# Storing the router weights to DRAM: the four copies per batch and the counts of their completion semaphore

A Trainium2 kernel in raw Bass, reviewed for correctness before it was run.

## The reference

~~~python
import numpy as np
import jax
import jax.numpy as jnp
def _softmax(x, axis=-1):
    return jax.nn.softmax(x, axis=axis)
def _gelu(x):
    return jax.nn.gelu(x, approximate=True)
def _silu(x):
    return jax.nn.silu(x)
def _sigmoid(x):
    return jax.nn.sigmoid(x)
def _layernorm(x, axis=-1, eps=1e-05):
    m = jnp.mean(x, axis=axis, keepdims=True)
    v = jnp.var(x, axis=axis, keepdims=True)
    return (x - m) / jnp.sqrt(v + eps)
def _scatter_add(tgt, idx, src, axis=0):
    return tgt.at[idx].add(src)
def _segment_sum(src, seg, n):
    return jax.ops.segment_sum(src, seg, n)
kernel_name = 'mk_decoder_preln_d1_seqx_r2_550fe2'
def setup_inputs(seed: int=0):
    np.random.seed(seed)
    _w = jnp.asarray
    def _rec_inputs():
        import jax
        import jax.numpy as jnp
        _rk = jax.random.key(seed)
        x = -0.0002928 + 1 * jax.random.normal(jax.random.fold_in(_rk, 1), (16, 224, 512), jnp.float32)
        _lenS = 224 - jax.random.randint(jax.random.fold_in(_rk, 7), (16,), 0, max(1, 224 // 4) + 1, jnp.int32)
        _lenS2 = 750 - jax.random.randint(jax.random.fold_in(_rk, 8), (16,), 0, max(1, 750 // 4) + 1, jnp.int32)
        _ctx_512P = jax.random.normal(jax.random.fold_in(_rk, 11), (16, 16, 256), jnp.float32)
        _ctx_512c = jax.random.dirichlet(jax.random.fold_in(_rk, 511), 0.3 * jnp.ones((16,), jnp.float32), (16, 750))
        _ctx_512t = jnp.einsum('bsk,bkd->bsd', _ctx_512c, _ctx_512P)
        _ctx_512t = _ctx_512t * jax.lax.rsqrt(jnp.mean(jnp.square(_ctx_512t)) + 1e-12) * 0.953939
        ctx_512 = -0.000514642 + 1.00011 * (_ctx_512t + 0.3 * jax.random.normal(jax.random.fold_in(_rk, 611), (16, 750, 256), jnp.float32))
        return (x, ctx_512)
    x, ctx_512 = _rec_inputs()
    def _L0_attn_setup():
        import jax, jax.numpy as jnp
        import numpy as np
        D_MODEL = 512
        RANK = 128
        INIT_ALPHA = 0.5
        key = jax.random.key(seed)
        ks = jax.random.split(key, 12)
        D, R = (D_MODEL, RANK)
        s = 0.02
        return {'x': jax.random.normal(ks[0], (4, 1024, D), dtype=jnp.float32), 'Wq': jax.random.normal(ks[1], (D, D), dtype=jnp.float32) * s, 'Wk': jax.random.normal(ks[2], (D, D), dtype=jnp.float32) * s, 'Wo': jax.random.normal(ks[3], (D, D), dtype=jnp.float32) * s, 'U_b': jax.random.normal(ks[4], (D, R), dtype=jnp.float32) * s, 'V_b': jax.random.normal(ks[5], (D, R), dtype=jnp.float32) * s, 'W_b': jax.random.normal(ks[6], (D, R), dtype=jnp.float32) * s, 'bias_b': jnp.zeros((D,), dtype=jnp.float32), 'U_t': jax.random.normal(ks[7], (D, R), dtype=jnp.float32) * s, 'V_t': jax.random.normal(ks[8], (D, R), dtype=jnp.float32) * s, 'W_t': jax.random.normal(ks[9], (D, R), dtype=jnp.float32) * s, 'X_t': jax.random.normal(ks[10], (D, R), dtype=jnp.float32) * s, 'bias_t': jnp.zeros((D,), dtype=jnp.float32), 'alpha': jnp.asarray(INIT_ALPHA, dtype=jnp.float32)}
    _L0_attn_all = _L0_attn_setup()
    _L0_attn_in = {k: v for k, v in _L0_attn_all.items() if k in ('Wq', 'Wk', 'Wo', 'U_b', 'V_b', 'W_b', 'bias_b', 'U_t', 'V_t', 'W_t', 'X_t', 'bias_t', 'alpha')}
    del _L0_attn_all
    def _L0_xattn_setup():
        import jax, jax.numpy as jnp
        import numpy as np
        DIM = 512
        LATENT_DIM = 256
        NUM_HEADS = 16
        HEAD_DIM = DIM // NUM_HEADS
        SCALE = HEAD_DIM ** (-0.5)
        key = jax.random.key(seed)
        k1, k2, k3, k4, k5 = jax.random.split(key, 5)
        B, xN, zN = (2, 1024, 1024)
        x = jax.random.normal(k1, (B, xN, DIM), dtype=jnp.float32)
        z = jax.random.normal(k2, (B, zN, LATENT_DIM), dtype=jnp.float32)
        Wq = jax.random.normal(k3, (DIM, DIM), dtype=jnp.float32) * DIM ** (-0.5)
        Wkv = jax.random.normal(k4, (2 * DIM, LATENT_DIM), dtype=jnp.float32) * LATENT_DIM ** (-0.5)
        Wo = jax.random.normal(k5, (DIM, DIM), dtype=jnp.float32) * DIM ** (-0.5)
        return {'x': x, 'z': z, 'Wq': Wq, 'Wkv': Wkv, 'Wo': Wo}
    _L0_xattn_all = _L0_xattn_setup()
    _L0_xattn_in = {k: v for k, v in _L0_xattn_all.items() if k in ('Wq', 'Wkv', 'Wo')}
    del _L0_xattn_all
    def _L0_ffn_setup():
        import jax, jax.numpy as jnp
        import numpy as np
        B, S, D, E, H, K = (64, 1024, 512, 32, 2048, 8)
        key = jax.random.key(seed)
        k0, k1, k2, k3 = jax.random.split(key, 4)
        x = jax.random.normal(k0, (B, S, D), jnp.float32)
        gate_w = jax.random.normal(k1, (E, D), jnp.float32) * (1.0 / np.sqrt(D))
        gate_b = jnp.zeros((E,), jnp.float32)
        w1 = jax.random.normal(k2, (E, D + 1, H), jnp.float32) * (1.0 / np.sqrt(D + 1))
        w2 = jax.random.normal(k3, (E, H + 1, D), jnp.float32) * (1.0 / np.sqrt(H + 1))
        return {'x': x, 'gate_w': gate_w, 'gate_b': gate_b, 'w1': w1, 'w2': w2}
    _L0_ffn_all = _L0_ffn_setup()
    _L0_ffn_in = {k: v for k, v in _L0_ffn_all.items() if k in ('gate_w', 'gate_b', 'w1', 'w2')}
    del _L0_ffn_all
    return {'x': x, 'ctx_512': ctx_512, 'L0_attn_Wq': _L0_attn_in['Wq'], 'L0_attn_Wk': _L0_attn_in['Wk'], 'L0_attn_Wo': _L0_attn_in['Wo'], 'L0_attn_U_b': _L0_attn_in['U_b'], 'L0_attn_V_b': _L0_attn_in['V_b'], 'L0_attn_W_b': _L0_attn_in['W_b'], 'L0_attn_bias_b': _L0_attn_in['bias_b'], 'L0_attn_U_t': _L0_attn_in['U_t'], 'L0_attn_V_t': _L0_attn_in['V_t'], 'L0_attn_W_t': _L0_attn_in['W_t'], 'L0_attn_X_t': _L0_attn_in['X_t'], 'L0_attn_bias_t': _L0_attn_in['bias_t'], 'L0_attn_alpha': _L0_attn_in['alpha'], 'L0_xattn_Wq': _L0_xattn_in['Wq'], 'L0_xattn_Wkv': _L0_xattn_in['Wkv'], 'L0_xattn_Wo': _L0_xattn_in['Wo'], 'L0_ffn_gate_w': _L0_ffn_in['gate_w'], 'L0_ffn_gate_b': _L0_ffn_in['gate_b'], 'L0_ffn_w1': _L0_ffn_in['w1'], 'L0_ffn_w2': _L0_ffn_in['w2']}
def reference(x, ctx_512, L0_attn_Wq, L0_attn_Wk, L0_attn_Wo, L0_attn_U_b, L0_attn_V_b, L0_attn_W_b, L0_attn_bias_b, L0_attn_U_t, L0_attn_V_t, L0_attn_W_t, L0_attn_X_t, L0_attn_bias_t, L0_attn_alpha, L0_xattn_Wq, L0_xattn_Wkv, L0_xattn_Wo, L0_ffn_gate_w, L0_ffn_gate_b, L0_ffn_w1, L0_ffn_w2):
    import jax
    import jax.numpy as jnp
    def _L0_attn_ref(x, Wq, Wk, Wo, U_b, V_b, W_b, bias_b, U_t, V_t, W_t, X_t, bias_t, alpha):
        import jax, jax.numpy as jnp
        import numpy as np
        D_MODEL = 512
        RANK = 128
        INIT_ALPHA = 0.5
        B, T, D = x.shape
        Q = x @ Wq.T
        K = x @ Wk.T
        counts = jnp.arange(1, T + 1, dtype=x.dtype)[None, :, None]
        Z = jnp.cumsum(x, axis=1) / counts
        a_b = Q @ V_b
        c_b = jnp.cumsum(K @ W_b, axis=1)
        bil = a_b * c_b @ U_b.T
        a_t = Q @ V_t
        c_t = jnp.cumsum(K @ W_t, axis=1)
        z_t = Z @ X_t
        tri = a_t * z_t * c_t @ U_t.T
        out = (bil + alpha * tri) / counts + (bias_b + alpha * bias_t)
        return out @ Wo.T
    def _L0_xattn_ref(x, z, Wq, Wkv, Wo):
        import jax, jax.numpy as jnp
        import numpy as np
        DIM = 512
        LATENT_DIM = 256
        NUM_HEADS = 16
        HEAD_DIM = DIM // NUM_HEADS
        SCALE = HEAD_DIM ** (-0.5)
        B, xN, _ = x.shape
        _, zN, _ = z.shape
        Q = (x @ Wq.T).reshape(B, xN, NUM_HEADS, HEAD_DIM)
        KV = (z @ Wkv.T).reshape(B, zN, 2, NUM_HEADS, HEAD_DIM)
        K = KV[:, :, 0]
        V = KV[:, :, 1]
        attn = jnp.einsum('bqhd,bkhd->bhqk', Q, K) * SCALE
        attn = jax.nn.softmax(attn, axis=-1)
        O = jnp.einsum('bhqk,bkhd->bqhd', attn, V).reshape(B, xN, DIM)
        return O @ Wo.T
    def _L0_ffn_ref(x, gate_w, gate_b, w1, w2):
        import jax, jax.numpy as jnp
        import numpy as np
        B, S, D, E, H, K = (64, 1024, 512, 32, 2048, 8)
        b, s, d = x.shape
        logits = jnp.einsum('bsd,ed->bse', x, gate_w) + gate_b
        probs = jax.nn.softmax(logits, axis=-2)
        vals_t, idx_t = jax.lax.top_k(probs.transpose(0, 2, 1), K)
        vals = vals_t.transpose(0, 2, 1)
        idx = idx_t.transpose(0, 2, 1)
        flat_idx = idx.reshape(b, K * E)
        tok = jnp.take_along_axis(x, flat_idx[:, :, None], axis=1)
        tok = tok.reshape(b, K, E, d)
        merged = jnp.einsum('bked,bke->bed', tok, vals)
        ones = jnp.ones(merged.shape[:-1] + (1,), merged.dtype)
        h = jnp.einsum('bei,eih->beh', jnp.concatenate([merged, ones], -1), w1)
        h = jax.nn.gelu(h, approximate=False)
        o = jnp.einsum('bej,ejo->beo', jnp.concatenate([h, ones], -1), w2)
        out_tok = jnp.einsum('beo,bke->bkeo', o, vals).reshape(b, K * E, d)
        out = jnp.zeros_like(x).at[jnp.arange(b)[:, None], flat_idx].add(out_tok)
        return out
    x = x + _L0_attn_ref(_layernorm(x, axis=-1), L0_attn_Wq, L0_attn_Wk, L0_attn_Wo, L0_attn_U_b, L0_attn_V_b, L0_attn_W_b, L0_attn_bias_b, L0_attn_U_t, L0_attn_V_t, L0_attn_W_t, L0_attn_X_t, L0_attn_bias_t, L0_attn_alpha)
    x = x + _L0_xattn_ref(_layernorm(x, axis=-1), ctx_512, L0_xattn_Wq, L0_xattn_Wkv, L0_xattn_Wo)
    x = x + _L0_ffn_ref(_layernorm(x, axis=-1), L0_ffn_gate_w, L0_ffn_gate_b, L0_ffn_w1, L0_ffn_w2)
    return x
_drawn_inputs = setup_inputs
def setup_inputs(seed=0):
    import zlib
    import numpy as np
    out = dict(_drawn_inputs(seed))
    spreads = {'L0_attn_bias_b': (0.0, 0.8), 'L0_attn_bias_t': (0.0, 2.0), 'L0_ffn_gate_b': (0.0, 0.8)}
    factors = {'L0_attn_Wq': 8.0,
     'L0_attn_Wk': 8.0,
     'L0_attn_U_b': 8.0,
     'L0_attn_V_b': 8.0,
     'L0_attn_W_b': 8.0,
     'L0_attn_U_t': 8.0,
     'L0_attn_V_t': 8.0,
     'L0_attn_W_t': 8.0,
     'L0_attn_X_t': 8.0,
     'ctx_512': 4.086,
     'L0_xattn_Wq': 8.0,
     'L0_xattn_Wkv': 3.671,
     'L0_xattn_Wo': 3.692,
     'L0_ffn_gate_w': 8.0,
     'L0_ffn_w1': 8.0,
     'L0_ffn_w2': 8.0}
    for name, (base, spread) in spreads.items():
        noise = np.random.default_rng([zlib.crc32(name.encode()), seed]).standard_normal(out[name].shape)
        drawn = base * np.exp(spread * noise) if base else spread * noise
        out[name] = jnp.asarray(drawn.astype(out[name].dtype))
    for name, factor in factors.items():
        out[name] = (out[name] * factor).astype(out[name].dtype)
    return out
~~~

## The kernel before

This version passed the check below.

Parts that the change does not touch are left out, as marked.

~~~python
from contextlib import ExitStack
import concourse.bass as bass
from concourse import mybir
F32 = mybir.dt.float32
F32R = mybir.dt.float32r
ALU = mybir.AluOpType
ACT = mybir.ActivationFunctionType
AX = mybir.AxisListType
P = 128
BANK = 512
TOPK = 8
EPS = 1e-5
NEG = -3.0e38
TIMETABLE = (
    [(0, s, j) for s, j in ((1, "v4"), (2, "v5"), (3, "q3"), (4, "k3.0"), (5, "k3.1"),
                            (6, "xt0"), (7, "xt1"), (9, "pa"), (11, "out0"), (13, "out1"),
                            (14, "pc"), (15, "pz"))]
    + [(1, s, j) for s, j in ((2, "mix0"), (3, "mix1"), (4, "ct0"), (5, "ct1"), (6, "ct2"),
                              (7, "ct3"), (8, "yt0"), (9, "yt1"), (11, "q0"), (12, "k0.0"),
                              (13, "k0.1"))]
    + [(2, s, j) for s, j in ((0, "rt0"), (1, "rt1"), (3, "gate"), (8, "q1"), (10, "k1.0"),
                              (11, "k1.1"), (13, "wt0"), (14, "wt1"))]
# ... lines 23 to 25 left out
NEXT = {"xt0", "xt1", "pa", "pc", "pz", "mix0", "mix1", "yt0", "yt1", "ct0", "ct1", "ct2", "ct3",
        "q0", "k0.0", "k0.1", "q1", "k1.0", "k1.1", "q2", "k2.0", "k2.1", "v0", "v1", "v2", "v3"}
PAST = {"out0", "out1", "rt0", "rt1", "gate", "wt0", "wt1", "merge", "mt"}
ORDER = [j for _, _, j in TIMETABLE]
STEPS = 16
UNIT_AT = 1
PV_AT = {6: 0, 10: 1}
LAST_PV_AT = 1
SUM_AT = {6: 0, 10: 1, 14: 2}
TURN_AT = 11
ROWS_AT = 13
LATE_AT = 2
MAXIMA = ((2, 2, 1, 0, 1, 2, 2, 2, 2, 1, 1), (1, 2, 0, 0, 2, 2, 2, 2, 2, 2, 1),
# ... lines 39 to 42 left out
def build(nc, x, ctx_in, aWq, aWk, aWo, U_b, V_b, W_b, bias_b, U_t, V_t, W_t, X_t, bias_t, alpha,
          xWq, xWkv, xWo, gate_w, gate_b, w1, w2, out):
    B, T, D = x.shape
    _, S, DC = ctx_in.shape
    R = V_b.shape[1]
    E, _, H = w1.shape
    NH = 16
    HD = D // NH
    SCALE = float(HD) ** -0.5
    KD, KC = D // P, DC // P
    TT = T // 2
    SK = 125
    NK = S // SK
    SC = (0, 376, S)
    G = KD
    LAST = B - 1
    assert T == 224 and NK * SK == S and R == P and G == 4 and 4 * HD == P and E == 32
    PRO = ["xt0", "xt1", "pa", "pc", "pz", "ct0", "ct1", "ct2", "ct3", "mix0", "mix1", "v0", "v1",
           "yt0", "yt1", "q0", "k0.0", "k0.1", "q1", "k1.0", "k1.1", "q2", "k2.0", "k2.1", "v2", "v3"]
    assert set(PRO) == NEXT and PRO[-2:] == ORDER[-2:]
    SEQ = {"pro": PRO, "first": [j for j in ORDER if j not in PAST], "mid": ORDER,
           "last": [j for j in ORDER if j not in NEXT], "tail": [j for j in ORDER if j in PAST]}
    N_PRO, N_FIRST, N_MID = len(PRO), len(SEQ["first"]), len(ORDER)
    BASE = {"pro": 0, "first": N_PRO, "mid": N_PRO + N_FIRST - N_MID,
# ... lines 67 to 88 left out
    with es:
        def sem(name):
            return es.enter_context(nc.semaphore(name))
        def sb(stack, name, shape, dt=F32):
            return stack.enter_context(nc.sbuf_tensor(name, shape, dt))
        bank = [es.enter_context(nc.psum_tensor(f"bank{i}", [P, BANK], F32)) for i in range(8)]
        router = nc.dram_tensor("router", [B, 4, E, T], F32).ap()
        o_parts = nc.dram_tensor("o_parts", [B, 4, E, D], F32).ap()
# ... lines 97 to 100 left out
        SLOTS = 8
        D1, H1 = KD * P, H
        HC = H // BANK
        HT = BANK // P
# ... lines 105 to 151 left out
        with ExitStack() as st:
# ... lines 153 to 176 left out
            loads = [("xq", n_xq[:], rows(xWq)), ("ao", n_ao[:], rows(aWo)),
# ... lines 178 to 185 left out
                     ("bt", bcol[:, 1, :], bias_t.rearrange("(k p) -> p k", p=P)),
                     ("al", al[:], alpha.to_broadcast((P, 1)))]
            loaded = {name: sem(f"loaded_{name}") for name, _, _ in loads}
            flips = []
# ... lines 190 to 199 left out
            NF = len(flips)
            N_SETUP = NF + 1 + 2 * KD + 2 + 1
            with nc.Block() as block:
# ... lines 203 to 297 left out
                def _(dve):
# ... lines 299 to 311 left out
                    dve.wait_ge(s_bias, 2)
                    nc.vector.tensor_copy(bwide[:], bmix[:].unsqueeze(2).to_broadcast([P, KD, TT])
                                          ).then_inc(s_bias, 1)
        def load_chunk(sp, e, q, slot):
            if q < 2:
                src = w1[bass.ds(e, 1), q * 2 * P:(q + 1) * 2 * P, :].rearrange(
                    "o (k p) n -> p (o k) n", p=P)
                dst = ring[:, slot, :].rearrange("p (k n) -> p k n", k=2)
                sp.dma_start(dst, src).then_inc(chunk_in[slot], 16)
                return
            t0 = (q - 2) * 2
            src = w2[bass.ds(e, 1), 0:H1, :].rearrange(
                "o (c t p) n -> p (o c) t n", t=HT, p=P)[:, :, t0:t0 + 2, :]
            dst = ring[:, slot, :].rearrange("p (c t n) -> p c t n", c=HC, t=2)
# ... lines 326 to 363 left out
        inv_sum = sb(lay, "inv_sum", [E, 1])
        weight = sb(lay, "weight", [P, T])
        expo = weight[0:E, :]
        weight_T = sb(lay, "weight_T", [TT, 2, E])
        merged = sb(lay, "merged", [P, D])
# ... lines 369 to 389 left out
        s_full1 = sem("s_full1")
        s_drained = sem("s_drained")
        q_max_ready = sem("q_max_ready")
        max_hi_ready = sem("max_hi_ready")
        max_ready = sem("max_ready")
        scores_ready = sem("scores_ready")
        probs_ready = sem("probs_ready")
        pv_done = sem("pv_done")
        keys_summed = sem("keys_summed")
        pool_chain = sem("pool_chain")
        den_done = sem("den_done")
        inv_ready = sem("inv_ready")
        o_ready = sem("o_ready")
        stats_done = sem("stats_done")
        agg_done = sem("agg_done")
        eps_done = sem("eps_done")
        rstd_done = sem("rstd_done")
        xh_ready = sem("xh_ready")
        xr_ready = sem("xr_ready")
        x_bias_ready = sem("x_bias_ready")
        x1_kept_ready = sem("x1_kept_ready")
        x2_stored = sem("x2_stored")
        top8_ready = sem("top8_ready")
        neg_ready = sem("neg_ready")
        router_chain = sem("router_chain")
        expo_ready = sem("expo_ready")
        weight_ready = sem("weight_ready")
        router_stored = sem("router_stored")
        constants = sem("constants")
        OUT = {"xt0": (xt_ready, 2, 0), "xt1": (xt_ready, 2, 1), "pa": (scanned, 3, 0),
               "pc": (scanned, 3, 1), "pz": (scanned, 3, 2), "mix0": (x1_ready, 2, 0),
               "mix1": (x1_ready, 2, 1), "yt0": (yt_ready, 2, 0), "yt1": (yt_ready, 2, 1),
               "out0": (x2_ready, 2, 0), "out1": (x2_ready, 2, 1), "rt0": (rt_ready, 2, 0),
               "rt1": (rt_ready, 2, 1), "gate": (logits_ready, 1, 0), "wt0": (wt_ready, 2, 0),
               "wt1": (wt_ready, 2, 1), "merge": (merged_ready, 1, 0), "mt": (mt_ready, 1, 0)}
        for i in range(4):
            OUT[f"ct{i}"] = (ctx_ready, 4, i)
            OUT[f"q{i}"] = (q_ready, 4, i)
            for c in range(2):
                OUT[f"k{i}.{c}"] = (k_ready, 8, 2 * i + c)
        for i in range(NK):
            OUT[f"v{i}"] = (v_ready, NK, i)
        def wait_out(eng, job, b):
            s, per, i = OUT[job]
            eng.wait_ge(s, b * per + (i + 1))
        def group_before(b, kt):
            return (kt - 1, b + 1) if kt else (G - 1, b)
        def isint(b):
            return isinstance(b, int)
        def jobs_at(kind, kt, s):
            return [j for g, st_, j in TIMETABLE if (g, st_) == (kt, s) and j in SEQ[kind]]
        def bank_of(job, kind):
            return bank[place(job, kind) % 2]
        def norm_no(which, kind, b):
            if kind == "first":
                return 2 + {0: 0, 1: 1}[which]
            if kind == "mid":
                return b * 3 + {0: 1, 1: 2, 2: 3}[which]
            if kind == "last":
                return LAST * 3 + 1
            return 3 * B - 1
        def chunk(c):
            return slice(SC[c], SC[c + 1])
        def batches(eng, step):
            step("pro", -1)
            step("first", 0)
            with eng.Fori(1, LAST) as b:
                step("mid", b)
            step("last", LAST)
            step("tail", LAST + 1)
        with nc.Block() as block:
            @block.sync
            def _(sp):
                def value(x):
                    return x if isint(x) else sp.snap(x)
                def load_x(b):
                    b = value(b)
                    sp.wait_ge(x1_ready, b * 2)
                    sp.dma_start(x_in[:], x[b, :, :].rearrange("(t p) d -> p t d", p=TT)
                                 if isint(b) else x[bass.ds(b, 1), :, :].rearrange(
                                     "o (t p) d -> p (o t) d", p=TT)).then_inc(x_loaded, 16)
                def load_ctx(b):
                    b = value(b)
                    sp.wait_ge(ctx_ready, b * 4)
                    sp.dma_start(ctx_nat[:], ctx_in[b, :, :].rearrange("(k p) d -> p k d", p=SK)
                                 if isint(b) else ctx_in[bass.ds(b, 1), :, :].rearrange(
                                     "o (k p) d -> p (o k) d", p=SK)).then_inc(ctx_loaded, 16)
                def stack(b, kt):
                    slot = kt
                    q_count = value(b * 4 + (kt + 1))
                    k_count = value(b * 8 + 2 * (kt + 1))
                    sp.wait_ge(q_ready, q_count)
                    for j in range(4):
                        src = slice(j * HD, (j + 1) * HD)
                        for r, part in enumerate((q_hi, q_hi, q_lo)):
                            sp.dma_start(q_st[slot][r * HD:(r + 1) * HD, j, :].bitcast(F32),
                                         part[src, :].bitcast(F32)).then_inc(q_stacked[slot], 16)
                    sp.wait_ge(k_ready, k_count)
                    for j in range(4):
                        src = slice(j * HD, (j + 1) * HD)
                        for r, part in enumerate((k_hi, k_lo, k_hi)):
                            sp.dma_start(k_st[slot][r * HD:(r + 1) * HD, j, :].bitcast(F32),
                                         part[src, :].bitcast(F32)).then_inc(k_stacked[slot], 16)
                def store(b):
                    sp.wait_ge(x2_ready, b * 2 + 2)
                    dst = out[b, :, :].rearrange("(t p) d -> p t d", p=TT) if isint(b) else \
                        out[bass.ds(b, 1), :, :].rearrange("o (t p) d -> p (o t) d", p=TT)
                    sp.dma_start(dst, x2[:]).then_inc(x2_stored, 16)
                def keep_weight(b):
                    sp.wait_ge(weight_ready, b + 1)
                    for q in range(4):
                        sp.dma_start(router[bass.ds(b, 1), q, :, :].rearrange("o e t -> e (o t)"),
                                     weight[0:E, :]).then_inc(router_stored, 16)
                def first_weights(slots):
                    for slot in slots:
                        load_chunk(sp, slot // 4, slot % 4, slot)
                def expert_biases():
                    QB = HC * HT
                    per = P // QB
                    for e in range(E):
                        r = e % per * QB
                        sp.dma_start(b1_rows[r:r + QB, e // per, :],
                                     w1[e, D1, :].rearrange("(q n) -> q n", n=P)
                                     ).then_inc(b1_loaded, 16)
                def step(kind, b):
                    if kind == "pro":
                        stack(0, 0)
                        stack(0, 1)
                        stack(0, 2)
                        return
                    if kind == "tail":
                        sp.wait_ge(scores_ready, (LAST * 4 + 3) * 12 + 1)
                        first_weights([6])
                        sp.wait_ge(scores_ready, (LAST * 4 + 4) * 12)
                        first_weights([7])
                        store(b - 1)
                        keep_weight(b - 1)
                        return
                    if kind != "last":
                        load_x(b + 1)
                    for kt in range(4):
                        if kt == 1 and kind != "first":
                            store(b - 1)
                        if kt == 0:
                            stack(b, 3)
                        elif kind != "last":
                            stack(b + 1, kt - 1)
                        if kt == 0 and kind != "last":
                            load_ctx(b + 1)
                        if kt == 3 and kind != "first":
                            keep_weight(b - 1)
                        if kind == "last" and kt == 1:
                            expert_biases()
                            sp.wait_ge(x1_ready, 2 * B)
                            first_weights([0])
                            sp.wait_ge(v_ready, NK * B)
                            sp.wait_ge(q_ready, 4 * B)
                            sp.wait_ge(k_ready, 8 * B)
                            first_weights([1, 2])
                            sp.wait_ge(q_stacked[3], 192 * B)
                            sp.wait_ge(k_stacked[3], 192 * B)
                            first_weights([3])
                        if kind == "last" and kt >= 2:
                            sp.wait_ge(scores_ready, (LAST * 4 + kt - 1) * 12)
                            first_weights([2 + kt])
                batches(sp, step)
                sp.wait_ge(x2_stored, 16 * B)
                sp.wait_ge(router_stored, 64 * B)
            @block.gpsimd
            def _(pool):
                def fill_constants():
                    pool.drain()
                    nc.gpsimd.memset(weight[:], 0.0).then_inc(constants, 1)
                    nc.gpsimd.memset(merged[:], 0.0).then_inc(constants, 1)
                    pool.wait_ge(constants, 2)
                    for i in range(G):
                        nc.gpsimd.memset(k_st[i][3 * HD:3 * HD + 2, :, :].bitcast(F32), 1.0
                                         ).then_inc(constants, 1)
                    pool.wait_ge(constants, 6)
                def root(which, n):
                    pool.drain()
                    pool.wait_ge(agg_done, n * 2 + 2)
                    nc.gpsimd.tensor_tensor(rstd[:, which, :], mean_var[:, which, :, 1],
                                            eps_tile[0:TT, :], ALU.add).then_inc(eps_done, 1)
                    pool.wait_ge(eps_done, n + 1)
                    nc.gpsimd.tensor_tensor(rstd[:, which, :], rstd[:, which, :],
                                            halves[0:TT, :], ALU.pow).then_inc(rstd_done, 1)
                def bias(b):
                    pool.drain()
                    pool.wait_ge(xh_ready, b * 4 + 2)
                    nc.gpsimd.tensor_tensor(x_in[:], x_in[:],
                                            bias_row[:].unsqueeze(1).to_broadcast([TT, 2, D]),
                                            ALU.add).then_inc(x_bias_ready, 1)
                def keep(b):
                    pool.drain()
                    pool.wait_ge(x1_ready, b * 2 + 2)
                    if not (isint(b) and b == 0):
                        pool.wait_ge(x2_ready, b * 2)
                    nc.gpsimd.tensor_tensor(
                        x1_kept[:], x1[:], ones[0:TT, 0:1].unsqueeze(2).to_broadcast([TT, 2, D]),
                        ALU.mult).then_inc(x1_kept_ready, 1)
                def sum_keys(b, kt, c):
                    p = probs[(3 * kt + c) % 2]
                    pool.drain()
                    pool.wait_ge(probs_ready, (b * 4 + kt) * 12 + (4 * c + 4))
                    lo, hi = p[:, :, 0:T], p[:, :, T:2 * T]
                    if c == 0:
                        if not (isint(b) and b == 0 and kt == 0):
                            pool.wait_ge(den_done, b * 4 + kt)
                        nc.gpsimd.tensor_tensor(psum_keys[:], lo, hi, ALU.add
                                                ).then_inc(keys_summed, 1)
                        return
                    pool.wait_ge(keys_summed, (b * 4 + kt) * 3 + c)
                    nc.gpsimd.tensor_tensor(psum_keys[:], psum_keys[:], lo, ALU.add
                                            ).then_inc(pool_chain, 1)
                    pool.wait_ge(pool_chain, (b * 4 + kt) * 2 + c)
                    nc.gpsimd.tensor_tensor(psum_keys[:], psum_keys[:], hi, ALU.add
                                            ).then_inc(keys_summed, 1)
                def step(kind, b):
                    if kind == "pro":
                        root(0, 0)
                        bias(0)
                        root(1, 1)
                        fill_constants()
                        return
                    if kind == "tail":
                        root(2, 3 * B - 1)
                        return
                    for kt in range(4):
                        for s in range(STEPS):
                            if (kt, s) == (1, 0):
                                keep(b)
                            if (kt, s) == (0, 3) and kind != "last":
                                root(0, norm_no(0, kind, b))
                            if (kt, s) == (0, 5) and kind != "last":
                                bias(b + 1)
                            if (kt, s) == (1, 5) and kind != "last":
                                root(1, norm_no(1, kind, b))
                            if (kt, s) == (1, 11) and kind != "first":
                                root(2, norm_no(2, kind, b))
                            if s in SUM_AT:
                                sum_keys(b, kt, SUM_AT[s])
                batches(pool, step)
            @block.scalar
            def _(act):
                def fill(job, kind, b):
                    bb = batch_of(job, kind, b)
                    ps = bank_of(job, kind)
                    s, per, i = OUT[job]
                    full = number(job, kind, b) + 1
                    if job[:2] in ("xt", "yt", "rt"):
                        dst = {"xt": xT, "yt": yT, "rt": rT}[job[:2]]
                        act.wait_ge(work_full, full)
                        nc.scalar.copy(dst[:, 2 * i:2 * i + 2, :].rearrange("p k n -> p (k n)"),
                                       ps[:, 0:2 * T]).then_inc(s, 1)
                    elif job[:2] == "ct":
                        kc, half = i % 2, i // 2
                        act.wait_ge(work_full, full)
                        nc.scalar.copy(ctx_T[:, kc, half * 3 * SK:(half + 1) * 3 * SK],
                                       ps[:, 0:3 * SK]).then_inc(s, 1)
                    elif job[0] == "q":
                        if not (isint(bb) and bb == 0 and i == 0):
                            slot, n = group_before(bb, i)
                            act.wait_ge(q_stacked[slot], n * 192)
                        act.wait_ge(work_full, full)
                        nc.scalar.copy(q_hi[:], ps[:, 0:T]).then_inc(q_hi_ready, 1)
                    elif job[0] == "k":
                        kt, c = i // 2, i % 2
                        if c == 0 and not (isint(bb) and bb == 0 and kt == 0):
                            slot, n = group_before(bb, kt)
                            act.wait_ge(k_stacked[slot], n * 192)
                        act.wait_ge(work_full, full)
                        nc.scalar.copy(k_hi[:, chunk(c)], ps[:, 0:SC[c + 1] - SC[c]]
                                       ).then_inc(k_hi_ready, 1)
                    elif job[0] == "v":
                        act.wait_ge(work_full, full)
                        nc.scalar.copy(v[:, i, :], ps[0:SK, :]).then_inc(s, 1)
                    elif job == "gate":
                        act.wait_ge(work_full, full)
                        nc.scalar.activation(logits[:], ps[0:E, 0:T], ACT.Identity,
                                             bias=gate_bias[:, 0:1]).then_inc(s, 1)
                    elif job[:2] == "wt":
                        act.wait_ge(work_full, full)
                        nc.scalar.copy(weight_T[:, i, :], ps[0:TT, 0:E]).then_inc(s, 1)
                    elif job == "merge":
                        if isint(bb) or kind == "mid":
                            act.wait_ge(constants, 4)
                        act.wait_ge(work_full, full)
                        nc.scalar.copy(merged[0:E, :], ps[0:E, :]).then_inc(s, 1)
                def router_exp(b):
                    if isint(b) and b == 0:
                        act.wait_ge(constants, 4)
                    else:
                        act.wait_ge(router_stored, b * 64)
                    act.wait_ge(neg_ready, b + 1)
                    nc.scalar.activation(expo[:], logits[:], ACT.Exp, bias=neg_top[:, 0:1],
                                         accum_out=expo_sum[:]).then_inc(expo_ready, 1)
                def exp(b, kt, u):
                    c, j = u // 4, u % 4
                    n = 3 * kt + c
                    if not (isint(b) and b == 0 and n < 2):
                        act.wait_ge(pv_done, b * 12 + (n - 1))
                        act.wait_ge(keys_summed, b * 12 + (n - 1))
                    act.wait_ge(scores_ready, (b * 4 + kt) * 12 + (u + 1))
                    nc.scalar.activation(probs[n % 2][:, j, :], bank[5 + u % 2][0:SK, 0:2 * T],
                                         ACT.Exp, scale=SCALE).then_inc(probs_ready, 1)
                def stack_max(b, kt):
                    slot = kt
                    act.wait_ge(max_ready, b * 4 + (kt + 1))
                    for r, part in enumerate((max_hi, max_lo)):
                        row = 3 * HD + r
                        act.dma_start(q_st[slot][row:row + 1, :, :].rearrange(
                            "o j (t n) -> o (j t) n", t=2).bitcast(F32), part[:, :].bitcast(F32)
                                     ).then_inc(max_stacked[slot], 16)
                def step(kind, b):
                    if kind in ("pro", "tail"):
                        for job in SEQ[kind]:
                            fill(job, kind, b)
                            if job == "gate":
                                router_exp(b - 1)
                            if job == "k1.1":
                                stack_max(0, 0)
                        return
                    for kt in range(4):
                        for s in range(STEPS):
                            for job in jobs_at(kind, kt, s):
                                fill(job, kind, b)
                            if (kt, s) == (2, 6) and kind != "first":
                                router_exp(b - 1)
                            if 0 <= s - UNIT_AT < 12:
                                exp(b, kt, s - UNIT_AT)
                            if s == ROWS_AT and kt < 3:
                                stack_max(b, kt + 1)
                            elif s == ROWS_AT and kind != "last":
                                stack_max(b + 1, 0)
                batches(act, step)
            @block.vector
            def _(dve):
                def relay_wait(b, place):
                    if not isint(b):
                        nc.vector.tensor_copy(relay[0:1, place + 1:place + 2], relay[0:1, 0:1])
                def norm_stats(which, n, src):
                    for t in range(2):
                        nc.vector.bn_stats(stats[:, which, t, :], src[:, t, :]
                                           ).then_inc(stats_done, 1)
                    for t in range(2):
                        dve.wait_ge(stats_done, n * 2 + (t + 1))
                        relay_wait(n, which * 2 + t)
                        nc.vector.bn_aggr(mean_var[:, which, t, :], stats[:, which, t, :]
                                          ).then_inc(agg_done, 1)
                def norm_apply(which, n, src, dst, s):
                    dve.wait_ge(rstd_done, n + 1)
                    for t in range(2):
                        nc.vector.tensor_scalar(dst[:, t, :], src[:, t, :],
                                                mean_var[:, which, t, 0:1],
                                                rstd[:, which, t:t + 1],
                                                ALU.subtract, ALU.mult).then_inc(s, 1)
                def mixer_stats(b, n):
                    dve.wait_ge(x_loaded, b * 16 + 16)
                    norm_stats(0, n, x_in)
                def mixer_apply(b, n):
                    if not (isint(b) and b == 0):
                        dve.wait_ge(yt_ready, b * 2)
                    norm_apply(0, n, x_in, xh, xh_ready)
                def attention_stats(b, n):
                    dve.wait_ge(x1_ready, b * 2 + 2)
                    norm_stats(1, n, x1)
                def attention_apply(b, n):
                    dve.wait_ge(xt_ready, b * 2 + 2)
                    norm_apply(1, n, x1, xh, xh_ready)
                def router_stats(b, n):
                    dve.wait_ge(x2_ready, b * 2 + 2)
                    norm_stats(2, n, x2)
                def router_apply(b, n):
                    dve.wait_ge(x2_stored, b * 16 + 16)
                    norm_apply(2, n, x2, xr, xr_ready)
                def fill(job, kind, b):
                    bb = batch_of(job, kind, b)
                    ps = bank_of(job, kind)
                    s, per, i = OUT[job]
                    full = number(job, kind, b) + 1
                    if job == "pa":
                        dve.wait_ge(work_full, full)
                        nc.vector.tensor_tensor(
                            a_mix[:], ps[:, 0:2 * T].rearrange("p (g n) -> p g n", g=2),
                            inv_count[:].unsqueeze(1).to_broadcast([P, 2, T]), ALU.mult
                        ).then_inc(s, 1)
                    elif job == "pc":
                        dve.wait_ge(work_full, full)
                        nc.vector.tensor_tensor_scan(c_mix[:, 0, :], ones[:], ps[:, 0:T], 0.0,
                                                     ALU.mult, ALU.add).then_inc(mixed, 1)
                        nc.vector.tensor_tensor_scan(c_mix[:, 1, :], ones[:], ps[:, T:2 * T], 0.0,
                                                     ALU.mult, ALU.add).then_inc(s, 1)
                    elif job == "pz":
                        dve.wait_ge(work_full, full)
                        nc.vector.tensor_tensor_scan(z_mix[:], ones[:], ps[:, 0:T], 0.0,
                                                     ALU.mult, ALU.add).then_inc(s, 1)
                        dve.wait_ge(scanned, bb * 3 + 2)
                        dve.wait_ge(mixed, bb * 4 + 1)
                        nc.vector.tensor_tensor(g_mix[:], a_mix[:], c_mix[:], ALU.mult
                                                ).then_inc(mixed, 1)
                        dve.wait_ge(scanned, bb * 3 + 3)
                        nc.vector.tensor_tensor(z_mix[:], z_mix[:], inv_count[:], ALU.mult
                                                ).then_inc(mixed, 1)
# ... lines 794 to 824 left out
                    elif job == "mt":
                        dve.wait_ge(work_full, full)
                        nc.vector.tensor_copy(
                            merged_T[:, :, :, bass.ds(bb, 1)],
                            ps[:].rearrange("p (k e o) -> p k e o", k=KD, o=1)[:, :, 0:E, :]
                        ).then_inc(s, 1)
# ... lines 831 to 842 left out
                def router_weight(b):
                    dve.wait_ge(expo_ready, b + 1)
                    nc.vector.reciprocal(inv_sum[:], expo_sum[:]).then_inc(router_chain, 1)
                    dve.wait_ge(router_chain, b * 3 + 3)
                    nc.vector.scalar_tensor_tensor(out=weight[0:E, :], in0=expo[:], scalar=inv_sum[:, 0:1],
                                                   in1=chosen[:], op0=ALU.mult, op1=ALU.mult
                                                   ).then_inc(weight_ready, 1)
# ... lines 850 to 950 left out
            def _(pe):
                def fill(job, kind, b):
# ... lines 953 to 1023 left out
                    elif job[:2] == "wt":
                        pe.wait_ge(weight_ready, bb + 1)
                        last = nc.tensor.transpose(ps[0:TT, 0:P], weight[:, i * TT:(i + 1) * TT],
                                                   ident[:])
                    elif job == "merge":
# ... lines 1029 to 1147 left out
        WAYS = 4
# ... lines 1149 to 1169 left out
        def load_tokens(sp, b, slot):
            sp.dma_start(fin[slot][:], out[bass.ds(b, 1), :, :].rearrange(
                "o (t p) d -> p (o t) d", p=TT)).then_inc(fin_loaded[slot], 16)
            sp.dma_start(pick_now[slot][:], router[bass.ds(b, 1), :, :, :].rearrange(
                "o c e t -> (o c e) t")).then_inc(fin_loaded[slot], 16)
        with nc.Block() as block:
            @block.sync
            def _(sp):
                def weights(i, e2, first):
# ... lines 1179 to 1190 left out
                    sp.dma_start(b2_wide[0:B, e2, :],
                                 w2[bass.ds(e, 1), H1, :].to_broadcast([B, D])
                                 ).then_inc(b2_loaded[e2], 16)
                weights(0, 0, True)
# ... lines 1195 to 1201 left out
            def _(pool):
                nc.gpsimd.memset(b2_wide[:], 0.0).then_inc(cleared, 1)
                nc.gpsimd.memset(tok[:], 0.0).then_inc(cleared, 1)
                def keep_parts(i, e2):
                    e = i * 2 + e2
                    pool.wait_ge(o_out, i * 2 + (e2 + 1))
                    for c in range(4):
                        pool.dma_start(o_parts[:, c, bass.ds(e, 1), :].rearrange(
                            "b o n -> b (o n)"), o_sb[c * 32:c * 32 + B, e2, :]
                        ).then_inc(o_stored[e2], 16)
# ... lines 1212 to 1235 left out
            def _(dve):
# ... lines 1237 to 1240 left out
                def take(i, e2, first):
# ... lines 1242 to 1244 left out
                    nc.vector.tensor_copy(tok[:, e2, :, 0:B],
                                          merged_T[:, :, bass.ds(e, 1), :].rearrange(
                                              "p k o b -> p (k o) b")).then_inc(tok_ready, 1)
                def add_biases(i, e2, first):
# ... lines 1249 to 1252 left out
                    for t in range(HT):
                        ps = bank[2 + e2][:, t * P:(t + 1) * P].rearrange("p (c m) -> p c m", c=HC)
                        last = nc.vector.tensor_tensor(
                            ps, ps, b1_T[:, bass.ds(e, 1), :, t].rearrange(
                                "p o c -> p (o c)").unsqueeze(2).to_broadcast([P, HC, 32]),
                            ALU.add)
                    last.then_inc(ht_biased, 1)
# ... lines 1260 to 1324 left out
        with nc.Block() as block:
            @block.sync
            def _(sp):
                def load(i, slot, first):
                    b = i * WAYS + slot
                    if not first:
                        sp.wait_ge(fin_stored[slot], i * 16)
                        load_tokens(sp, b, slot)
                    sp.dma_start(o_in[slot][:], o_parts[bass.ds(b, 1), :, :, :].rearrange(
                        "o c e n -> (o c e) n")).then_inc(fin_loaded[slot], 16)
                for slot in range(WAYS):
# ... lines 1336 to 1340 left out
            def _(act):
                def turn(i, slot):
                    b = i * WAYS + slot
                    act.wait_ge(fin_ready, i * (2 * WAYS) + (slot * 2 + 2))
                    act.dma_start(out[bass.ds(b, 1), :, :].rearrange(
                        "o (t p) d -> p (o t) d", p=TT), fin[slot][:]
                    ).then_inc(fin_stored[slot], 16)
# ... lines 1348 to 1378 left out
_INS = ["x", "ctx_512", "L0_attn_Wq", "L0_attn_Wk", "L0_attn_Wo", "L0_attn_U_b", "L0_attn_V_b",
# ... lines 1380 to 1382 left out
def kernel(**inputs):
# ... lines 1384 to 1388 left out
    for name in _INS:
# ... lines 1390 to 1393 left out
        args.append(nc.dram_tensor(f"in_{name}", a.shape, mybir.dt.from_np(a.dtype),
                                   kind="ExternalInput").ap())
    args.append(nc.dram_tensor("out_0", inputs["x"].shape, F32, kind="ExternalOutput").ap())
# ... lines 1397 to 1400 left out
~~~

## The change

Each batch's router weights `[E, T]` must stand four times in the DRAM tensor `router`, so that a later pass can load them as 128 rows. The change writes all four copies with one DMA, whose SBUF source repeats along a broadcast axis and whose destination is `router[b]` viewed as `e, copy, t`. The sync engine issues one transfer per batch instead of four, and every wait on `router_stored` counts 16 per batch instead of 64.

~~~diff
--- before.py
+++ after.py
@@ -496,11 +496,11 @@
                         out[bass.ds(b, 1), :, :].rearrange("o (t p) d -> p (o t) d", p=TT)
                     sp.dma_start(dst, x2[:]).then_inc(x2_stored, 16)
                 def keep_weight(b):
                     sp.wait_ge(weight_ready, b + 1)
-                    for q in range(4):
-                        sp.dma_start(router[bass.ds(b, 1), q, :, :].rearrange("o e t -> e (o t)"),
-                                     weight[0:E, :]).then_inc(router_stored, 16)
+                    sp.dma_start(router[bass.ds(b, 1), :, :, :].rearrange("o c e t -> e (o c) t"),
+                                 weight[0:E, :].unsqueeze(1).to_broadcast([E, 4, T])
+                                 ).then_inc(router_stored, 16)
                 def first_weights(slots):
                     for slot in slots:
                         load_chunk(sp, slot // 4, slot % 4, slot)
                 def expert_biases():
@@ -553,9 +553,9 @@
                             sp.wait_ge(scores_ready, (LAST * 4 + kt - 1) * 12)
                             first_weights([2 + kt])
                 batches(sp, step)
                 sp.wait_ge(x2_stored, 16 * B)
-                sp.wait_ge(router_stored, 64 * B)
+                sp.wait_ge(router_stored, 16 * B)
             @block.gpsimd
             def _(pool):
                 def fill_constants():
                     pool.drain()
@@ -679,9 +679,9 @@
                 def router_exp(b):
                     if isint(b) and b == 0:
                         act.wait_ge(constants, 4)
                     else:
-                        act.wait_ge(router_stored, b * 64)
+                        act.wait_ge(router_stored, b * 16)
                     act.wait_ge(neg_ready, b + 1)
                     nc.scalar.activation(expo[:], logits[:], ACT.Exp, bias=neg_top[:, 0:1],
                                          accum_out=expo_sum[:]).then_inc(expo_ready, 1)
                 def exp(b, kt, u):
~~~

## The check

The check is the build for the chip, then a run in the instruction-level simulator with its race detector on. The run must end, and the outputs must be finite and agree with the reference within bounds. The ways it can end:

A. it passes
B. a data race: two accesses to the same memory (SBUF, PSUM or DRAM) that nothing orders, a PSUM bank conflict among them
C. a semaphore race: a wait that different increments can meet, or an increment or clear that is not ordered with a wait and can change what the wait sees
D. deadlock or hang: instructions wait on each other for ever, whether the build finds the cycle, the simulator stops, or the run times out
E. NaN or inf turns up in an output or on the way
F. wrong values: finite, but they differ from the reference by more than the check allows
G. a read of memory that was never written or still holds another tile's data, or an access out of bounds
H. the build refuses the kernel: no space, an operand or instruction that the hardware rules do not allow, or a check of the builder such as low-precision accumulation
I. the chip stops the program with an error

## The review, before the run

**Shapes and layout.** `router` is `[B, 4, E, T]`. The slice `router[bass.ds(b, 1), :, :, :]` viewed as `"o c e t -> e (o c) t"` has steps (T, E·T, 1) and counts (32, 4, 224). Merging `(o c)` is legal because `o` has size 1 and its step is 4·E·T. The same form, a size-1 dynamic axis merged with the next, already stands in `load_x` and `load_ctx`.

The source `weight[0:E, :].unsqueeze(1).to_broadcast([E, 4, T])` has one partition row per step in dim 0, then step 0 count 4, then step 1 count 224. Both sides are `[32, 4, 224]` fp32, so no cast is asked of the sync queue.

Element (e, c, t) receives `weight[e, t]`, which is what the four old transfers wrote. The reader `"o c e t -> (o c e) t"` in `load_tokens` sees an unchanged layout.

**DMA rules.** The Trainium skill's page "DMA: Bandwidth & Descriptors" allows a source to repeat elements and objects only to a repeated destination. Here the destination names each element once: c moves by 7168 elements, while e and t together cover 0 to 7167. Partitions come from dim 0 alone, and the later source steps stay inside the row. The slowest dimension is 32 on both sides, so all 16 engines take part. There are 128 runs of 896 bytes, or 8 per engine, far below any descriptor limit.

**Increments against waits.** `keep_weight(b - 1)` runs in "mid" for b = 1..14 (batches 0..13), in "last" (14) and in "tail" (15). That is 16 calls and 256 counts, and `sp.wait_ge(router_stored, 16 * B)` asks for 256.

On ScalarE, `router_exp(b)` waits for `b * 16`. In "mid" at b = 1 it asks for 0. In "last" it handles batch 14 and asks for 224, which batches 0..13 supply. In "tail" it handles batch 15 and asks for 240, which the "last" store supplies. No threshold exceeds what has already been issued, so no new cycle appears. The sync stream's order is otherwise the same.

**Reuse of `weight`.** `expo` is `weight[0:E, :]`, so the `Exp` of the next batch overwrites the DMA's source. The write follows `act.wait_ge(router_stored, b * 16)`, the full count of the previous store. VectorE's `router_weight` writes only after `expo_ready`, so it inherits that order. The PE transposes that read `weight` finish before ScalarE's `wt` copies, and those precede the next `router_exp` in ScalarE's program order.

**Semaphore race.** Store b+1 needs `weight_ready` at b+2, which needs `router_exp(b+1)`, which needs store b complete. Only one transfer on `router_stored` is in flight at a time, so partial completions of two transfers cannot mix to meet a threshold.

**First trip.** In "mid" at b = 1 the index is a register, so `router_exp` skips `constants` and its `router_stored` wait is trivially met. The old expression `b * 64` was also 0 there, so the ordering of the pool's memset before `expo` is unchanged.

**DRAM reads.** `load_tokens` is defined and used after the block whose sync stream ends with the 256 wait. All four copies of every batch have landed by then.

**Numerics and initialisation.** The values are copied bit for bit. `weight_ready` precedes the read, so nothing unwritten is stored.

**Least trust.** The step-0 middle axis on an SBUF-side DMA source deserves the least trust. The visible DMAs broadcast only from DRAM (`alpha`, `b2_wide`), though `unsqueeze(1).to_broadcast` serves compute operands elsewhere. Second is a user of `router_stored` in the omitted lines still counting 64. The writers and readers of `weight` that are shown need no further wait.

Chances: A 93%, B 1.5%, C 1%, D 1.5%, E 0.3%, F 0.7%, G 0.5%, H 1.3%, I 0.2%.

Forecast: A

## The result

The version passed the check.

## Which parts matter

Each of these was run through the same check:

- the change without its part at lines 500 to 502 (from `for q in range(4):`) of the kernel before: passed the check
- the change without its part at lines 557 to 557 (from `sp.wait_ge(router_stored, 64 * B)`) of the kernel before: deadlocked ("DeadlockException: Deadlock detected! / simulate(): machine quiescent with 5 timeline(s) still parked — deadlock: /   core 0 I-5605: parked on SemWait { wait: SyncWait { sync_type: semaphore, id: 194, ant_name: Some("router_stored"), wait_mode: sem_ge_imm, wait_value: Some(1024), wait_reg: None }, receive_overhead_ns: 0 }")
- the change without its part at lines 683 to 683 (from `act.wait_ge(router_stored, b * 64)`) of the kernel before: deadlocked ("DeadlockException: Deadlock detected! / simulate(): machine quiescent with 10 timeline(s) still parked — deadlock: /   core 0 I-1778: parked on SemWait { wait: SyncWait { sync_type: semaphore, id: 194, ant_name: Some("router_stored"), wait_mode: sem_ge_reg, wait_value: None, wait_reg: Some("Activation_tmp_1775") }, receive_overhead_ns: 4 }")

## Why

**One transfer now stands for four.** `keep_weight` issues one DMA. Its destination is `router[bass.ds(b, 1), :, :, :].rearrange("o c e t -> e (o c) t")` and its source is `weight[0:E, :].unsqueeze(1).to_broadcast([E, 4, T])`. Both count 32, 4 and 224 elements, so element (e, c, t) of the router gets `weight[e, t]`, as with the four old copies. The partition axis leads on the SBUF side, the repeated axis has step 0, and the destination names each element once. The build accepted this and the outputs agreed with the reference.

A likely slip is to put the copy axis first on the SBUF side, so that partitions are stepped by a later dimension. The Trainium skill's page "DMA: Bandwidth & Descriptors" says such a pattern builds and then addresses the wrong bytes on the chip. That variant was not run.

**The final count.** `keep_weight(b - 1)` runs 14 times in "mid" (b = 1 to 14), once in "last" and once in "tail". That gives 16 stores of 16, or 256, which is what `sp.wait_ge(router_stored, 16 * B)` asks for. With this part left out, the old line asked for 64 · 16 = 1024, and the simulator found a timeline parked on `router_stored` with `wait_value: Some(1024)`. In code order this wait follows `batches(sp, step)` in the sync stream, so every store stands before it. Nothing is left that could raise the count above 256.

**The per-batch count.** `router_exp(b)` writes `expo`, which is `weight[0:E, :]`, the source of the previous store. `act.wait_ge(router_stored, b * 16)` holds that write until all earlier stores are complete. With this part left out the run deadlocked on a register-valued wait, which fits the "mid" loop.

By count, trip b = 1 asks for 0 and passes. Trip b = 2 calls `router_exp(1)` and asks for 64, while only the store of batch 0 has come before, giving 16. The wait stands at (2, 6) in ScalarE's trip. The next store, `keep_weight(1)`, stands at `kt == 3` of the sync engine's same trip. It needs `weight_ready`, which needs `expo_ready`, which needs the parked `router_exp(1)`. ScalarE thus waits for a store that waits for ScalarE. The message does not print the trip.

**One transfer in flight.** The store of batch b + 1 needs `router_exp(b + 1)`, which has waited for `(b + 1) * 16`. Partial completions of two stores therefore cannot mix to meet a threshold.

**What the evidence does not settle.** The four old DMAs with the new, lower waits also passed. Each batch then adds 64, so `b * 16` no longer shows that the previous batch's copies are complete, and 256 is reached after four batches' worth of increments. No run shows why that mix passed. The check is therefore seen to catch a threshold that is too high, but it did not object to this one that is too low. The safety of the lower waits rests on counting them against the single DMA.

## On a chip

The simulator pass leaves open how the chip's hardware descriptor path handles a step-0 middle axis on the SBUF source of a sync-queue DMA. That it is allowed rests on the Trainium skill's page "DMA: Bandwidth & Descriptors", which lets a source repeat and takes partitions from dim 0. Nothing here was run on a chip.

## The review in hindsight

The forecast of A was right. The deciding step was the count of calls: "That is 16 calls and 256 counts, and `sp.wait_ge(router_stored, 16 * B)` asks for 256", together with the check that no `router_exp` threshold exceeds what has already been issued. The two runs with a wait left at its old value both deadlocked, which confirms that these counts had to move with the DMA.

The review also closed the opposite risk, a threshold that is too low, by counting `b * 16` as "the full count of the previous store" and by showing that "Only one transfer on `router_stored` is in flight at a time". That argument mattered more than the result shows, because the mix of four DMAs and the lower waits passed the same check.

Its least-trusted place, the step-0 axis on the SBUF source, held in the build and in the simulator. No real flaw stands out in the parts that can be checked from the code shown.

## What to carry to other kernels

When several DMAs on one semaphore become one, recount every wait on that semaphore over all trips. Here either wait left at the old value deadlocked. Prove by hand that no threshold has become too low as well, since four DMAs against the lowered waits passed this check. For a replicated store, keep the partition axis first on the SBUF side, let the source repeat, and name each destination element once.
